# A change to a kernel

A Trainium2 kernel in raw Bass. Each change is traced through the code before it is run; then its result is given, and at the end why.

## The inputs

From the reference program:

~~~python
kernel_name = 'mk_conv_preact_d2_conv_nchw64_r2_238195'
~~~

The reference program's inputs, by name, type and shape:

~~~text
x: float32 [4, 32, 128, 128]
L0_conv_W_in: float32 [255, 32]
L0_conv_W_dw: float32 [85, 1, 3, 3]
L0_conv_fft_weight: float32 [85, 1, 1, 8, 5]
L0_conv_W_out: float32 [32, 85]
L1_conv_W_in: float32 [255, 32]
L1_conv_W_dw: float32 [85, 1, 3, 3]
L1_conv_fft_weight: float32 [85, 1, 1, 8, 5]
L1_conv_W_out: float32 [32, 85]
~~~

## The kernel

This version passes the check below.

~~~python
from contextlib import ExitStack
import numpy as np
import concourse.bass as bass
import concourse.mybir as mybir
F32 = mybir.dt.float32
F16 = mybir.dt.float16
I32 = mybir.dt.int32
ALU = mybir.AluOpType
ACT = mybir.ActivationFunctionType
AX = mybir.AxisListType
LAYERS = 2
B, C, H, W = 4, 32, 128, 128
HID = 85
P = 8
Q = 4
BW = W // Q
TH, TW = 16, 8
PIX = TH * TW
STRIPS = BW // TW
TPS = H // TH
TPI = STRIPS * TPS
LT = B * TPI
TILES = LAYERS * LT
ALL = LAYERS * B * STRIPS
SC = (H + 2) * TW
SW = H * TW
IW = H * BW
GC = Q * HID
XS = 16.0
WS = 32.0
BS = 256.0
US = 1 / 128
SS = XS * WS
EPS = 1e-5
HI, LO = 0, 1
LEAD = 3
DRAIN = 4
WARM = 40
KH = P * (P // 2 + 1)
A, BB, T = range(3)
KINDS = 3
GROUPS = [((HI, 0, HI), (HI, 1, HI)),
          ((HI, 0, LO), (HI, 1, LO)),
          ((LO, 0, HI), (LO, 1, HI)),
          ((HI, -1, HI), (HI, -1, LO))]
PASSES = [(A, -1), (A, 0), (A, 1), (BB, -1), (BB, 0), (BB, 1), (T, -1)]
NPASS = len(PASSES)
ORDER = (0, 1, -1)
PROJECTIONS = 3
TAPS = 11
PLACED = PROJECTIONS + TAPS
PAIRS_HI = [(k, q) for k in (0, 1, 3) for q in range(Q)]
PAIRS_LO = [(2, q) for q in range(Q)]
THIRDS = [(k, q) for q in range(Q) for k in range(3)]
FIRST_LOADS = [(PAIRS_HI[i::3], PAIRS_LO[i::3], THIRDS[i::3]) for i in range(3)]
STATS = [(0, 0), (0, 1), (0, 2), (1, 0), (0, 3), (1, 1), (1, 2), (1, 3)]
GATHER = {2: 23, 3: 36, 4: 55, 5: 68, 6: 100, 7: 132}
GATHER[1] = 0
READ, AGGREGATE = 2, 5
def build(nc, x_in, edges_in, w_raw, w_fft, w_out, basis, inverse, eye32, fold, sums, y_out):
    ctx = ExitStack()
    with ctx:
        def sb(name, shape, dt=F32):
            return ctx.enter_context(nc.sbuf_tensor(name, shape, dt))
        def sem(name):
            return ctx.enter_context(nc.semaphore(name))
        x = sb("x", [128, B, H, BW])
        edge = [sb(f"edge{i}", [128, B, 2, H]) for i in range(LAYERS)]
        out_edge = sb("out_edge", [128, 2, H])
        xn = sb("xn", [128, H, TW + 2])
        parts = [sb(f"parts{i}", [128, 2, 3, SC], F16) for i in range(2)]
        stack = [sb(f"stack{i}", [128, KINDS, Q, SC], F16) for i in range(2)]
        yo = [sb(f"yo{i}", [128, SW]) for i in range(2)]
        bas = sb("bas", [128, 2, 128], F16)
        inv = sb("inv", [128, 2, 128], F16)
        id32 = sb("id32", [128, 128])
        fold_sb = sb("fold_sb", [KH, 128])
        raw = [sb(f"raw{i}", [128, 12 * HID]) for i in range(LAYERS)]
        win = [r[:, 0:3 * HID] for r in raw]
        wdw = [r[:, 3 * HID:] for r in raw]
        fft = [sb(f"fft{i}", [KH, HID]) for i in range(LAYERS)]
        vh = sb("vh", [128, 9, HID], F16)
        vl = sb("vl", [128, 9, HID], F16)
        wh = sb("wh", [128, 3 * HID], F16)
        wl = sb("wl", [128, 3 * HID], F16)
        amax = sb("amax", [128, LAYERS, 3])
        top = sb("top", [3, LAYERS])
        spread = sb("spread", [3, LAYERS, 3])
        ones = sb("ones", [3, 128])
        tops = sb("tops", [128, LAYERS, 2])
        p2 = sb("p2", [128, LAYERS, 2])
        ip2 = sb("ip2", [128, LAYERS, 2])
        cw = [sb(f"cw{i}", [128, NPASS, HID], F16) for i in range(LAYERS)]
        pw = [sb(f"pw{i}", [128, 2, HID], F16) for i in range(LAYERS)]
        weff = [sb(f"weff{i}", [128, HID]) for i in range(LAYERS)]
        wo = [sb(f"wo{i}", [HID, C]) for i in range(LAYERS)]
        gsc = [sb(f"gsc{i}", [128, 1]) for i in range(LAYERS)]
        osc = [sb(f"osc{i}", [128, 1]) for i in range(LAYERS)]
        st = [sb(f"st{i}", [128, 2 * STRIPS, 6]) for i in range(LAYERS)]
        gathered = sb("gathered", [128, Q, 2 * STRIPS * 6])
        inside = sb("inside", [128, 2])
        mv = sb("mv", [128, len(STATS), 2])
        ve = sb("ve", [128, 1])
        power = sb("power", [128, 1])
        nr = sb("nr", [128, 3])
        rstd = sb("rstd", [128, len(STATS)])
        rstd_edge = sb("rstd_edge", [128, len(STATS), 2])
        table = sb("table", [128, 1])
        uh = sb("uh", [128, 2, GC], F16)
        ul = sb("ul", [128, 2, GC], F16)
        g = sb("g", [128, 2, GC])
        y32 = sb("y32", [128, 2, GC])
        yh = sb("yh", [128, 2, GC], F16)
        yl = sb("yl", [128, 2, GC], F16)
        f = sb("f", [128, 2, GC])
        ft = sb("ft", [HID, 4, Q, 128])
        def bank(name):
            return ctx.enter_context(nc.psum_tensor(name, [128, 512], F32))
        ps_s = [bank("ps_s0"), bank("ps_s1")]
        ps_u = [bank("ps_u0"), bank("ps_u1")]
        ps_g, ps_z, ps_ft, ps_o = (bank(n) for n in ("ps_g", "ps_z", "ps_ft", "ps_o"))
        s_id = sem("s_id")
        s_basis = sem("s_basis")
        s_fold_in = sem("s_fold_in")
        s_w = [sem(f"s_w{i}") for i in range(LAYERS)]
        s_wo = sem("s_wo")
        s_x0 = [sem(f"s_x0_{i}") for i in range(STRIPS)]
        s_x = [sem(f"s_x{i}") for i in range(B)]
        s_edge_in = [sem(f"s_edge_in{i}") for i in range(2)]
        s_zero = sem("s_zero")
        s_amax = sem("s_amax")
        s_turned = sem("s_turned")
        s_spread = sem("s_spread")
        s_top = sem("s_top")
        s_fold = sem("s_fold")
        s_weff = sem("s_weff")
        s_chain = sem("s_chain")
        s_ready = sem("s_ready")
        s_scaled = sem("s_scaled")
        s_merged = sem("s_merged")
        s_wh = sem("s_wh")
        s_wl = sem("s_wl")
        s_vh = sem("s_vh")
        s_vl = sem("s_vl")
        s_table = sem("s_table")
        s_st = sem("s_st")
        s_sent = sem("s_sent")
        s_gathered = sem("s_gathered")
        s_mv = sem("s_mv")
        s_var = sem("s_var")
        s_root = sem("s_root")
        s_power = sem("s_power")
        s_nr1 = sem("s_nr1")
        s_nr2 = sem("s_nr2")
        s_rstd = sem("s_rstd")
        s_norm = sem("s_norm")
        s_cleared = sem("s_cleared")
        s_out_edge = sem("s_out_edge")
        s_edge = sem("s_edge")
        s_xn = sem("s_xn")
        s_xh = sem("s_xh")
        s_xl = sem("s_xl")
        s_stk = [[sem(f"s_stk_{kind}{i}") for kind in ("pairs", "thirds")] for i in range(2)]
        s_first = [[sem(f"s_first_{kind}_{i}") for kind in ("pairs", "thirds")] for i in ("act", "pool")]
        s_u = sem("s_u")
        s_uh = sem("s_uh")
        s_ul = sem("s_ul")
        s_z = sem("s_z")
        s_y = sem("s_y")
        s_yh = sem("s_yh")
        s_yl = sem("s_yl")
        s_gate = sem("s_gate")
        s_gelu = sem("s_gelu")
        s_s = sem("s_s")
        s_f = sem("s_f")
        s_ftp = sem("s_ftp")
        s_ft = sem("s_ft")
        s_o = sem("s_o")
        s_res = sem("s_res")
        s_out = [sem(f"s_out{i}") for i in range(2)]
        block = ctx.enter_context(nc.Block())
        def need(eng, semaphore, value):
            if value > 0:
                eng.wait_ge(semaphore, value)
        def steps():
            return range(-LEAD, TILES + DRAIN)
        def live(i, offset):
            return 0 <= i + offset < TILES
        def layer(tile):
            return tile // LT
        def place(strip):
            return strip // (B * STRIPS), strip // STRIPS % B, strip % STRIPS
        def staged(i, parts_of_a_strip):
            if i < 0:
                at = 2 * (i + LEAD)
                return 1, [p for p in parts_of_a_strip.values() if at <= p < at + 2 or i == -1 and p > at]
            strip, at = i // TPS + 2, i % TPS
            return strip, [parts_of_a_strip[at]] if at in parts_of_a_strip and strip < ALL else []
        def norms(strip):
            return strip + 1 + 2 * (strip // STRIPS) + (1 if strip % STRIPS < STRIPS - 1 else 2)
        def load_pair(eng, strip, load, loaded):
            k, q = load
            (part, dx, _), (part2, dx2, _) = GROUPS[k]
            src = parts[strip % 2][C * q:C * q + C, part, dx + 1:dx2 + 2, :]
            if dx2 == dx:
                src = src.broadcast_to([C, 2, SC])
            eng.dma_start(stack[strip % 2][C * k:C * k + C, A:BB + 1, q, :], src).then_inc(loaded, 16)
        def load_third(eng, strip, load, loaded):
            k, q = load
            eng.dma_start(stack[strip % 2][C * k:C * k + C, T, q, 0:SC - TW * k],
                          parts[strip % 2][C * q:C * q + C, LO, 0, TW * k:SC]).then_inc(loaded, 16)
        def load_strip(eng, strip, loads, loaded):
            hi, lo, thirds = loads
            need(eng, s_s, (strip - 1) * TPS)
            for k in (0, 1, 3):
                _, (_, dx, _) = GROUPS[k]
                eng.wait_ge(s_xh, 3 * strip + ORDER.index(dx) + 1)
                for load in hi:
                    if load[0] == k:
                        load_pair(eng, strip, load, loaded[0])
            eng.wait_ge(s_xl, 3 * strip + ORDER.index(1) + 1)
            for load in lo:
                load_pair(eng, strip, load, loaded[0])
            eng.wait_ge(s_xl, 3 * strip + ORDER.index(-1) + 1)
            for load in thirds:
                load_third(eng, strip, load, loaded[1])
        def store(sp, strip):
            at = (strip - B * STRIPS) * SW
            sp.wait_ge(s_res, (strip + 1) * TPS // 2)
            sp.dma_start(y_out[:, at:at + SW], yo[strip % 2][:, :]).then_inc(s_out[strip % 2], 16)
        @block.sync
        def _(sp):
            def load_image(b):
                sp.dma_start(x[:, b, :, :].rearrange("p r w -> p (r w)"),
                             x_in[:, b * IW:(b + 1) * IW]).then_inc(s_x[b], 16)
            for k in range(STRIPS):
                rows = H // STRIPS
                sp.dma_start(x[:, 0, rows * k:rows * k + rows, :].rearrange("p r w -> p (r w)"),
                             x_in[:, rows * BW * k:rows * BW * (k + 1)]).then_inc(s_x0[k], 16)
            sp.dma_start(edge[0][:, 0, :, :], edges_in[:, 0, :, :]).then_inc(s_edge_in[0], 16)
            sp.dma_start(bas[:, :, :], basis).then_inc(s_basis, 16)
            sp.dma_start(inv[:, :, :], inverse).then_inc(s_basis, 16)
            for l in range(LAYERS):
                sp.dma_start(wo[l][:, :], w_out[l]).then_inc(s_wo, 16)
            sp.dma_start(raw[1][:, :], w_raw[1]).then_inc(s_w[1], 16)
            sp.dma_start(fft[1][:, :], w_fft[1]).then_inc(s_w[1], 16)
            load_image(1)
            load_strip(sp, 0, FIRST_LOADS[0], s_stk[0])
            sp.dma_start(edge[0][:, 1:B, :, :], edges_in[:, 1:B, :, :]).then_inc(s_edge_in[1], 16)
            load_image(2)
            for strip in range(1, ALL):
                load_strip(sp, strip, (PAIRS_HI, PAIRS_LO, THIRDS), s_stk[strip % 2])
                if strip == 1:
                    load_image(3)
                if strip >= B * STRIPS + 2:
                    store(sp, strip - 2)
            for strip in (ALL - 2, ALL - 1):
                store(sp, strip)
            for parity in s_out:
                sp.wait_ge(parity, 16 * B * STRIPS // 2)
        @block.tensor
        def _(pe):
            mm = nc.tensor.matmul
            pe.wait_ge(s_id, 16)
            for l in range(LAYERS):
                pe.wait_ge(s_amax, l + 1)
                nc.tensor.transpose(ps_g[0:3, 128 * l:128 * l + 128], amax[:, l, :], id32[:, :]).then_inc(s_turned, 1)
                if l == 0:
                    pe.wait_ge(s_fold_in, 16)
                mm(ps_u[l][:, 0:HID], fold_sb[:, :], fft[l][:, :], start=True, stop=True).then_inc(s_fold, 1)
                pe.wait_ge(s_spread, l + 1)
                mm(ps_z[:, 4 * l:4 * l + 3], ones[:, :], spread[:, l, :], start=True, stop=True).then_inc(s_top, 1)
            pe.wait_ge(s_basis, 32)
            pe.wait_ge(s_wo, 16 * LAYERS)
            pe.wait_ge(s_xh, len(ORDER))
            for k in range(WARM):
                mm(ps_ft[:, 0:256], bas[:, 0, :], inv[:, :, :].rearrange("p a n -> p (a n)"), start=True, stop=True)
            def pixels(kind, i, q, dy, rows=128):
                at = TW * (1 + TH * (i % TPS) + dy)
                return stack[(i // TPS) % 2][0:rows, kind, q, at:at + PIX]
            def conv(i, q):
                w = cw[layer(i)]
                for m, (kind, dy) in enumerate(PASSES):
                    rows = 3 * C if kind == T else 128
                    mm(ps_s[i % 2][:, HID * q:HID * (q + 1)], pixels(kind, i, q, dy, rows), w[0:rows, m, :],
                       start=(q == 0 and m == 0), stop=False)
            def project(bank, which, i, bands):
                for q in bands:
                    t = mm(bank[:, HID * q:HID * (q + 1)], pixels(A, i, q, 0), pw[layer(i)][:, which, :],
                           start=(q == 0), stop=(q == Q - 1))
                return t
            def stacks_loaded(strip, kind):
                def count(loads):
                    return 16 * (len(loads[0] + loads[1]), len(loads[2]))[kind]
                usual = count((PAIRS_HI, PAIRS_LO, THIRDS))
                less = 0 if strip % 2 else usual - count(FIRST_LOADS[0])
                pe.wait_ge(s_stk[strip % 2][kind], (strip // 2 + 1) * usual - less)
                if strip == 0:
                    for k in (1, 2):
                        pe.wait_ge(s_first[k - 1][kind], count(FIRST_LOADS[k]))
            for i in steps():
                if live(i, 0):
                    need(pe, s_f, i - 1)
                    if i % TPS == 0:
                        stacks_loaded(i // TPS, 1)
                    if i % LT == 0:
                        pe.wait_ge(s_ready, PLACED * (layer(i) + 1))
                    conv(i, 0)
                if live(i, -2):
                    k = i % 2
                    need(pe, s_f, i - 1)
                    need(pe, s_ft, i - 2)
                    for q in range(Q):
                        t = nc.tensor.transpose(ps_ft[0:HID, q * 128:(q + 1) * 128],
                                                f[:, k, HID * q:HID * (q + 1)], id32[:, :])
                    t.then_inc(s_ftp, 1)
                if live(i, -4) and i % 2 == 0:
                    k = (i - 4) % 4
                    need(pe, s_ft, i - 2)
                    need(pe, s_res, (i - 4) // 2)
                    for q in range(Q):
                        o = mm(ps_o[C * q:C * q + C, 0:256], wo[layer(i - 4)][:, :], ft[:, k:k + 2, q, :],
                               start=True, stop=True)
                    o.then_inc(s_o, 1)
                if live(i, 0):
                    need(pe, s_gelu, i)
                    project(ps_g, 1, i, range(Q // 2))
                    conv(i, 1)
                if live(i, 3):
                    if (i + 3) % TPS == 0:
                        stacks_loaded((i + 3) // TPS, 0)
                    if (i + 3) % LT == 0:
                        pe.wait_ge(s_ready, PLACED * layer(i + 3) + PROJECTIONS)
                        pe.wait_ge(s_weff, LAYERS)
                    need(pe, s_uh, i + 2)
                    need(pe, s_ul, i + 2)
                    project(ps_u[(i + 3) % 2], 0, i + 3, range(Q)).then_inc(s_u, 1)
                if live(i, 0):
                    project(ps_g, 1, i, range(Q // 2, Q)).then_inc(s_gate, 1)
                    conv(i, 2)
                if live(i, 2):
                    k = i % 2
                    need(pe, s_uh, i + 3)
                    need(pe, s_y, i + 2)
                    mm(ps_z[:, 0:GC], bas[:, 0, :], uh[:, k, :], start=True, stop=False)
                    mm(ps_z[:, 0:GC], bas[:, 1, :], uh[:, k, :], start=False, stop=False)
                    need(pe, s_ul, i + 3)
                    mm(ps_z[:, 0:GC], bas[:, 0, :], ul[:, k, :], start=False, stop=True).then_inc(s_z, 1)
                if live(i, 0):
                    conv(i, 3)
                    s, k = ps_s[i % 2], i % 2
                    need(pe, s_yh, i + 1)
                    mm(s[:, 0:GC], inv[:, 0, :], yh[:, k, :], start=False, stop=False)
                    mm(s[:, 0:GC], inv[:, 1, :], yh[:, k, :], start=False, stop=False)
                    need(pe, s_yl, i + 1)
                    mm(s[:, 0:GC], inv[:, 0, :], yl[:, k, :], start=False, stop=True).then_inc(s_s, 1)
        @block.scalar
        def _(act):
            act.dma_start(raw[0][:, :], w_raw[0]).then_inc(s_w[0], 16)
            act.dma_start(fft[0][:, :], w_fft[0]).then_inc(s_w[0], 16)
            act.dma_start(id32[:, :], eye32).then_inc(s_id, 16)
            act.dma_start(fold_sb[:, :], fold).then_inc(s_fold_in, 16)
            def hi_of_projection(l):
                act.wait_ge(s_scaled, l + 1)
                need(act, s_ready, PLACED * l)
                need(act, s_wl, l)
                nc.scalar.activation(wh[:, :], win[l], ACT.Copy).then_inc(s_wh, 1)
            def hi_of_taps(l):
                act.wait_ge(s_merged, l + 1)
                need(act, s_vl, l)
                nc.scalar.activation(vh[:, :, :].rearrange("p t o -> p (t o)"), wdw[l], ACT.Copy).then_inc(s_vh, 1)
            def rows(group):
                return slice(C * group, C * group + C)
            def projection(l, k):
                act.wait_ge(s_wh, l + 1)
                act.wait_ge(s_wl, l + 1)
                w = (wh, wl, wh)[k]
                nc.scalar.activation(pw[l][rows(k), :, :], w[rows(k), HID:3 * HID].rearrange("p (a o) -> p a o", a=2),
                                     ACT.Copy).then_inc(s_ready, 1)
            def taps(l, kind, k):
                act.wait_ge(s_vh, l + 1)
                act.wait_ge(s_vl, l + 1)
                _, dx, part = GROUPS[k][kind]
                nc.scalar.activation(cw[l][rows(k), 3 * kind:3 * kind + 3, :], (vh, vl)[part][rows(k), dx + 1::3, :],
                                     ACT.Copy).then_inc(s_ready, 1)
            def third(l, k):
                act.wait_ge(s_vh, l + 1)
                nc.scalar.activation(cw[l][rows(k), 6, :], vh[rows(k), 3 * k, :], ACT.Copy).then_inc(s_ready, 1)
            def placing(l, n):
                if n < PROJECTIONS:
                    projection(l, n)
                elif n < PROJECTIONS + 8:
                    taps(l, (n - PROJECTIONS) // 4, (n - PROJECTIONS) % 4)
                else:
                    third(l, n - PROJECTIONS - 8)
            def hi_part(strip, dx):
                act.wait_ge(s_xn, norms(strip))
                if dx == ORDER[0]:
                    need(act, s_s, (strip - 2) * TPS + 1)
                nc.scalar.activation(
                    parts[strip % 2][:, HI, 1 + dx, TW:TW + SW].rearrange("p (r w) -> p r w", w=TW),
                    xn[:, :, 1 + dx:1 + dx + TW], ACT.Copy).then_inc(s_xh, 1)
            act.wait_ge(s_table, 1)
            nc.scalar.activation(table[:, :], table[:, :], ACT.Gelu)
            act.wait_ge(s_zero, 4 + LAYERS)
            hi_of_projection(0)
            hi_of_taps(0)
            for n in range(PLACED):
                placing(0, n)
            for dx in ORDER:
                hi_part(0, dx)
            load_strip(act, 0, FIRST_LOADS[1], s_first[0])
            for i in steps():
                if i < 0:
                    for part in staged(i, {1: 1, 3: 3, 5: 5})[1]:
                        hi_part(1, ORDER[part // 2])
                if live(i, -2):
                    need(act, s_ftp, i - 1)
                    need(act, s_o, (i - 6) // 2 + 1)
                    nc.scalar.activation(ft[:, (i - 2) % 4, :, :].rearrange("p q n -> p (q n)"), ps_ft[0:HID, 0:Q * 128],
                                         ACT.Copy).then_inc(s_ft, 1)
                if live(i, 3):
                    k = (i + 3) % 2
                    need(act, s_u, i + 4)
                    need(act, s_z, i + 2)
                    nc.scalar.activation(uh[:, k, :], ps_u[k][:, 0:GC], ACT.Copy, scale=US).then_inc(s_uh, 1)
                if live(i, 0):
                    need(act, s_gate, i + 1)
                    need(act, s_f, i - 1)
                    nc.scalar.activation(g[:, i % 2, :], ps_g[:, 0:GC], ACT.Gelu,
                                         scale=gsc[layer(i)][:, 0:1]).then_inc(s_gelu, 1)
                if live(i, 2):
                    need(act, s_y, i + 3)
                    need(act, s_s, i + 1)
                    nc.scalar.activation(yh[:, i % 2, :], y32[:, i % 2, :], ACT.Copy).then_inc(s_yh, 1)
                strip, mine = staged(i, {1: 1, 3: 3, 5: 5})
                if i >= 0:
                    for part in mine:
                        hi_part(strip, ORDER[part // 2])
                if i == 40:
                    hi_of_projection(1)
                if i == 48:
                    hi_of_taps(1)
                if 64 <= i < LT - 8 and i % TPS in (0, TPS - 1):
                    placing(1, 2 * (i // TPS - 8) + (i % TPS == TPS - 1))
        @block.gpsimd
        def _(pool):
            nc.gpsimd.memset(power[:, :], -0.5).then_inc(s_power, 1)
            pool.wait_ge(s_power, 1)
            nc.gpsimd.memset(edge[1][:, :, :, :], 0.0).then_inc(s_cleared, 1)
            def send(e):
                l, b = STATS[e]
                pool.wait_ge(s_st, e + 1)
                pool.dma_start(sums[e], st[l][:, :, :].rearrange("p a b -> p (a b)")).then_inc(s_sent, 16)
            def gather(e):
                pool.wait_ge(s_sent, 16 * (e + 1))
                need(pool, s_mv, e)
                for q in range(Q):
                    pool.dma_start(gathered[C * q:C * q + C, :, :],
                                   sums[e].rearrange("(q c) n -> c q n", q=Q)).then_inc(s_gathered, 16)
            def root(e):
                pool.wait_ge(s_var, e + 1)
                nc.gpsimd.tensor_tensor(nr[:, 0:1], ve[:, :], power[:, :], ALU.pow).then_inc(s_root, 1)
            def edge_out(b, side):
                strip = STRIPS * b + (STRIPS - 1) * side
                pool.wait_ge(s_res, (strip + 1) * TPS // 2)
                need(pool, s_edge, 16 * (2 * b + side - 1))
                nc.gpsimd.tensor_copy(out_edge[:, side, :], x[:, b, :, (BW - 1) * side]).then_inc(s_out_edge, 1)
            def edge_across(b, side):
                pool.wait_ge(s_out_edge, 2 * b + side + 1)
                if side:
                    dst, src = edge[1][C:128, b, 0, :], out_edge[0:128 - C, 1, :]
                else:
                    pool.wait_ge(s_cleared, 1)
                    dst, src = edge[1][0:128 - C, b, 1, :], out_edge[C:128, 0, :]
                pool.dma_start(dst, src).then_inc(s_edge, 16)
            send(0)
            gather(0)
            root(0)
            load_strip(pool, 0, FIRST_LOADS[2], s_first[1])
            for i in steps():
                if live(i, 2):
                    k = i % 2
                    need(pool, s_s, i + 1)
                    need(pool, s_yh, i + 3)
                    nc.gpsimd.tensor_tensor(yl[:, k, :], y32[:, k, :], yh[:, k, :], ALU.subtract).then_inc(s_yl, 1)
                for e, at in GATHER.items():
                    if i == at:
                        send(e)
                    if i == at + READ:
                        gather(e)
                    if i == at + AGGREGATE + 1:
                        root(e)
                strip = (i - 4) // TPS - 1
                if 0 <= strip < B * STRIPS and strip % STRIPS in (0, STRIPS - 1):
                    b, side = strip // STRIPS, strip % STRIPS // (STRIPS - 1)
                    if i % TPS == 4:
                        edge_out(b, side)
                    if i % TPS == 5:
                        edge_across(b, side)
        @block.vector
        def _(dve):
            links = [0]
            v = nc.vector
            def link(ins):
                links[0] += 1
                ins.then_inc(s_chain, 1)
                dve.wait_ge(s_chain, links[0])
            def maxima(l):
                dve.wait_ge(s_w[l], 32)
                for k, (rows, w) in enumerate(((128, win[l]), (128, wdw[l]), (KH, fft[l][:, :]))):
                    last = v.tensor_reduce(amax[0:rows, l, k:k + 1], w, AX.X, ALU.max, apply_absolute_value=True)
                last.then_inc(s_amax, 1)
            def turned(l):
                dve.wait_ge(s_turned, l + 1)
                link(v.tensor_reduce(top[:, l:l + 1], ps_g[0:3, 128 * l:128 * l + 128], AX.X, ALU.max))
                dve.wait_ge(s_id, 16)
                v.tensor_scalar(spread[:, l, :], id32[0:3, 0:3], top[:, l:l + 1], None, ALU.mult).then_inc(s_spread, 1)
            def scales(l):
                dve.wait_ge(s_top, l + 1)
                every = ps_z[:, 4 * l:4 * l + 3]
                v.tensor_scalar(tops[:, l, 0:1], every[:, 0:1], 1e-30, None, ALU.max)
                link(v.tensor_reduce(tops[:, l, 1:2], every[:, 1:3], AX.X, ALU.max))
                link(v.tensor_scalar(tops[:, l, 1:2], tops[:, l, 1:2], 1e-30, None, ALU.max))
                link(v.tensor_scalar(p2[:, l, :].bitcast(I32), tops[:, l, :].bitcast(I32), 0x7F800000, None,
                                     ALU.bitwise_and))
                link(v.reciprocal(ip2[:, l, :], p2[:, l, :]))
                v.tensor_scalar(gsc[l][:, :], p2[:, l, 0:1], 1.0 / SS, None, ALU.mult)
                v.tensor_scalar(osc[l][:, :], p2[:, l, 0:1], p2[:, l, 1:2], 1.0 / SS, ALU.mult, ALU.mult)
            def scale(l):
                v.tensor_scalar(win[l], win[l], ip2[:, l, 0:1], WS, ALU.mult, ALU.mult).then_inc(s_scaled, 1)
            def merge(l):
                taps = wdw[l].rearrange("p (t o) -> p t o", t=9)
                dve.wait_ge(s_scaled, l + 1)
                v.scalar_tensor_tensor(taps, taps, ip2[:, l, 1:2],
                                       win[l][:, None, 0:HID].broadcast_to([128, 9, HID]),
                                       ALU.mult, ALU.mult).then_inc(s_merged, 1)
            def lo_of_projection(l):
                dve.wait_ge(s_wh, l + 1)
                need(dve, s_ready, PLACED * l)
                v.tensor_tensor(wl[:, :], win[l], wh[:, :], ALU.subtract).then_inc(s_wl, 1)
            def lo_of_taps(l):
                dve.wait_ge(s_vh, l + 1)
                v.tensor_tensor(vl[:, :, :], wdw[l].rearrange("p (t o) -> p t o", t=9), vh[:, :, :],
                                ALU.subtract).then_inc(s_vl, 1)
            def spectrum(l):
                dve.wait_ge(s_fold, l + 1)
                v.tensor_scalar(weff[l][:, :], ps_u[l][:, 0:HID], ip2[:, l, 1:2], 1.0 / (BS * BS * US),
                                ALU.mult, ALU.mult).then_inc(s_weff, 1)
            def image_stats(b, n):
                rows = H // (2 * STRIPS)
                e = STATS.index((0, b))
                if b == 0:
                    dve.wait_ge(s_x0[n // 2], 16)
                elif n == 0:
                    dve.wait_ge(s_x[b], 16)
                    dve.wait_ge(s_sent, 16 * (STATS.index((0, b - 1)) + 1))
                last = v.bn_stats(st[0][:, n, :], x[:, b, rows * n:rows * n + rows, :].rearrange("p r w -> p (r w)"))
                if n == 2 * STRIPS - 1:
                    last.then_inc(s_st, 1)
            def strip_stats(strip):
                _, b, k = place(strip)
                if k == 0 and b > 0:
                    dve.wait_ge(s_sent, 16 * (STATS.index((1, b - 1)) + 1))
                for h in range(2):
                    row = H // 2 * h
                    last = v.bn_stats(st[1][:, 2 * k + h, :], x[:, b, row:row + H // 2, TW * k:TW * k + TW])
                if k == STRIPS - 1:
                    last.then_inc(s_st, 1)
            def aggregate(e):
                dve.wait_ge(s_gathered, 16 * Q * (e + 1))
                v.bn_aggr(mv[:, e, :], gathered[:, :, :].rearrange("p a b -> p (a b)")).then_inc(s_mv, 1)
            def variance(e):
                dve.wait_ge(s_mv, e + 1)
                v.tensor_scalar(ve[:, :], mv[:, e, 1:2], EPS, None, ALU.add).then_inc(s_var, 1)
            def refine(e):
                dve.wait_ge(s_root, e + 1)
                v.tensor_scalar(nr[:, 1:2], nr[:, 0:1], nr[:, 0:1], ve[:, 0:1], ALU.mult, ALU.mult).then_inc(s_nr1, 1)
            def refine_more(e):
                dve.wait_ge(s_nr1, e + 1)
                v.tensor_scalar(nr[:, 2:3], nr[:, 1:2], -0.5, 1.5, ALU.mult, ALU.add).then_inc(s_nr2, 1)
            def inverse_root(e):
                dve.wait_ge(s_nr2, e + 1)
                v.tensor_scalar(rstd[:, e:e + 1], nr[:, 2:3], nr[:, 0:1], XS, ALU.mult, ALU.mult).then_inc(s_rstd, 1)
            def edge_root(e):
                dve.wait_ge(s_rstd, e + 1)
                v.tensor_scalar(rstd_edge[:, e, :], inside[:, :], rstd[:, e:e + 1], None, ALU.mult).then_inc(s_norm, 1)
            NORMALIZING = [aggregate, variance, refine, refine_more, inverse_root, edge_root]
            def norm(strip):
                l, b, k = place(strip)
                e = STATS.index((l, b))
                dve.wait_ge(s_norm, e + 1)
                need(dve, s_xl, 3 * strip)
                left, right = (1 if k == 0 else 0), TW + (1 if k == STRIPS - 1 else 2)
                v.tensor_scalar(xn[:, :, left:right], x[:, b, :, TW * k + left - 1:TW * k + right - 1],
                                mv[:, e, 0:1], rstd[:, e:e + 1], ALU.subtract, ALU.mult).then_inc(s_xn, 1)
                if k in (0, STRIPS - 1):
                    if l == 0:
                        dve.wait_ge(s_edge_in[min(b, 1)], 16)
                    else:
                        dve.wait_ge(s_edge, 16 * 2 * (b + 1))
                    side = 0 if k == 0 else 1
                    v.tensor_scalar(xn[:, :, (TW + 1) * side], edge[l][:, b, side, :],
                                    mv[:, e, 0:1], rstd_edge[:, e, side:side + 1],
                                    ALU.subtract, ALU.mult).then_inc(s_xn, 1)
            def lo_part(strip, dx):
                dve.wait_ge(s_xn, norms(strip))
                dve.wait_ge(s_xh, 3 * strip + ORDER.index(dx) + 1)
                part = parts[strip % 2][:, :, 1 + dx, TW:TW + SW].rearrange("p a (r w) -> p a r w", w=TW)
                v.tensor_tensor(part[:, LO], xn[:, :, 1 + dx:1 + dx + TW], part[:, HI],
                                ALU.subtract).then_inc(s_xl, 1)
            v.memset(table[:, :], 0.0).then_inc(s_table, 1)
            v.memset(ones[:, :], 1.0)
            link(v.memset(amax[:, :, :], 0.0))
            for i in range(2):
                v.memset(parts[i][:, :, :, 0:TW], 0.0).then_inc(s_zero, 1)
                v.memset(parts[i][:, :, :, SC - TW:SC], 0.0).then_inc(s_zero, 1)
            for l in range(LAYERS):
                v.memset(pw[l][:, :, :], 0.0).then_inc(s_zero, 1)
            link(v.memset(inside[:, :], 1.0))
            v.memset(inside[0:C, 0:1], 0.0)
            link(v.memset(inside[128 - C:128, 1:2], 0.0))
            maxima(0)
            for n, between in enumerate((None, None, lambda: turned(0), None, lambda: scales(0), lambda: scale(0),
                                         None, None)):
                if between:
                    between()
                image_stats(0, n)
            merge(0)
            spectrum(0)
            lo_of_projection(0)
            lo_of_taps(0)
            maxima(1)
            turned(1)
            scales(1)
            spectrum(1)
            for piece in NORMALIZING:
                piece(0)
            norm(0)
            for dx in ORDER:
                lo_part(0, dx)
            for n in range(2 * STRIPS):
                image_stats(1, n)
            for i in steps():
                if live(i, -1):
                    k = (i - 1) % 2
                    need(dve, s_s, i)
                    need(dve, s_gelu, i)
                    need(dve, s_ftp, i - 2)
                    v.tensor_tensor(f[:, k, :], ps_s[k][:, 0:GC], g[:, k, :], ALU.mult).then_inc(s_f, 1)
                if live(i, -5) and i % 2 == 1:
                    tile = i - 5
                    l, b, k = place(tile // TPS)
                    row = TH * (tile % TPS)
                    need(dve, s_o, tile // 2 + 1)
                    if l == LAYERS - 1 and tile % TPS == 0:
                        need(dve, s_out[k % 2], 16 * ((tile // TPS - B * STRIPS) // 2))
                    xv = x[:, b, row:row + 2 * TH, TW * k:TW * k + TW]
                    staging = yo[k % 2][:, TW * row:TW * (row + 2 * TH)].rearrange("p (r w) -> p r w", w=TW)
                    v.scalar_tensor_tensor(xv if l + 1 < LAYERS else staging,
                                           ps_o[:, 0:256].rearrange("p (r w) -> p r w", w=TW),
                                           osc[l][:, 0:1], xv, ALU.mult, ALU.add).then_inc(s_res, 1)
                    if l + 1 < LAYERS and i % TPS == 3:
                        dve.wait_ge(s_res, tile // 2 + 1)
                        strip_stats(tile // TPS)
                strip, mine = staged(i, {0: 0, 2: 2, 4: 4, 6: 6})
                for part in mine:
                    if part == 0:
                        norm(strip)
                    else:
                        lo_part(strip, ORDER[part // 2 - 1])
                if live(i, 3):
                    k = (i + 3) % 2
                    need(dve, s_uh, i + 4)
                    need(dve, s_z, i + 2)
                    v.scalar_tensor_tensor(ul[:, k, :], ps_u[k][:, 0:GC], US, uh[:, k, :],
                                           ALU.mult, ALU.subtract).then_inc(s_ul, 1)
                if live(i, 2):
                    k = i % 2
                    need(dve, s_z, i + 3)
                    need(dve, s_yl, i + 1)
                    v.tensor_tensor(y32[:, k, :].rearrange("p (q o) -> p q o", q=Q),
                                    ps_z[:, 0:GC].rearrange("p (q o) -> p q o", q=Q),
                                    weff[layer(i + 2)][:, None, :].broadcast_to([128, Q, HID]),
                                    ALU.mult).then_inc(s_y, 1)
                for b in (2, 3):
                    at = i - TPI * (b - 2)
                    if at in (1, 5, 7, 9, 13, 15, 17, 21):
                        image_stats(b, (1, 5, 7, 9, 13, 15, 17, 21).index(at))
                for e, at in GATHER.items():
                    if 0 <= i - at - AGGREGATE < len(NORMALIZING):
                        NORMALIZING[i - at - AGGREGATE](e)
                for piece, at in ((scale, 39), (merge, 47), (lo_of_projection, 55), (lo_of_taps, 63)):
                    if i == at:
                        piece(1)
def fourier():
    yy, xx = np.meshgrid(np.arange(P), np.arange(P), indexing="ij")
    comps, sources, seen = [], [], set()
    for kh in range(P):
        for kw in range(P // 2 + 1):
            if (kh, kw) in seen:
                continue
            mirror = ((-kh) % P, (-kw) % P)
            seen |= {(kh, kw), mirror}
            theta = 2 * np.pi * (kh * yy + kw * xx) / P
            src = [(kh, kw), mirror] if kw in (0, P // 2) else [(kh, kw)]
            if mirror == (kh, kw):
                comps.append(np.cos(theta) / P)
                sources.append(src[:1])
            else:
                for wave in (np.cos(theta), np.sin(theta)):
                    comps.append(wave * np.sqrt(2) / P)
                    sources.append(src)
    assert len(comps) == P * P
    return np.stack([c.reshape(-1) for c in comps], 1), sources
def constants():
    basis, sources = fourier()
    full = np.zeros((PIX, PIX))
    for pix in range(PIX):
        r, c = divmod(pix, TW)
        full[pix, (r // P) * P * P:(r // P + 1) * P * P] = basis[(r % P) * P + c]
    full *= BS
    def split(m):
        hi = m.astype(np.float16)
        return hi, (m - hi.astype(np.float64)).astype(np.float16)
    fold = np.zeros((KH, 128), np.float32)
    for k, src in enumerate(sources):
        for kh, kw in src:
            fold[kh * (P // 2 + 1) + kw, [k, P * P + k]] += 1.0 / len(src)
    return {"basis": np.stack(split(full), 1), "inverse": np.stack(split(full.T), 1), "eye32": np.eye(128, dtype=np.float32),
            "fold": fold}
def kernel(**inputs):
    import concourse.bacc as bacc
    from concourse.bass_utils import run_bass_kernel_spmd
    x = np.asarray(inputs["x"]).reshape(B, C, H, Q, BW).transpose(3, 1, 0, 2, 4)
    edges = np.zeros((Q, C, B, 2, H), x.dtype)
    edges[1:, :, :, 0] = x[:-1, ..., -1]
    edges[:-1, :, :, 1] = x[1:, ..., 0]
    arrays = {"x": np.ascontiguousarray(x).reshape(Q * C, B * IW), "edges": edges.reshape(Q * C, B, 2, H)}
    for l in range(LAYERS):
        raw = {k: np.asarray(inputs[f"L{l}_conv_{k}"]) for k in ("W_in", "W_dw", "fft_weight", "W_out")}
        w_in = np.tile(raw["W_in"].T, (Q, 1))
        w_dw = np.broadcast_to(raw["W_dw"].reshape(HID, 9).T.reshape(9 * HID), (Q * C, 9 * HID))
        arrays[f"w_raw{l}"] = np.ascontiguousarray(np.concatenate([w_in, w_dw], 1))
        arrays[f"w_fft{l}"] = np.ascontiguousarray(raw["fft_weight"].reshape(HID, -1).T)
        arrays[f"w_out{l}"] = np.ascontiguousarray(raw["W_out"].T)
    arrays.update(constants())
    nc = bacc.Bacc("TRN2", target_bir_lowering=False, num_devices=1)
    ap = {k: nc.dram_tensor("in_" + k, a.shape, mybir.dt.from_np(a.dtype), kind="ExternalInput").ap()
          for k, a in arrays.items()}
    y = nc.dram_tensor("out_y", (Q * C, B * IW), F32, kind="ExternalOutput").ap()
    sums = [nc.dram_tensor(f"sums{e}", (128, 2 * STRIPS * 6), F32, kind="Internal").ap() for e in range(len(STATS))]
    per_layer = [[ap[f"{k}{l}"] for l in range(LAYERS)] for k in ("w_raw", "w_fft", "w_out")]
    build(nc, ap["x"], ap["edges"], *per_layer, ap["basis"], ap["inverse"], ap["eye32"], ap["fold"], sums, y)
    got = run_bass_kernel_spmd(nc, [{"in_" + k: a for k, a in arrays.items()}], core_ids=[0])
    y = got.results[0]["out_y"].reshape(Q, C, B, STRIPS, H, TW)
    return np.ascontiguousarray(y.transpose(2, 1, 4, 0, 3, 5)).reshape(B, C, H, W)
~~~

## The check

Each version is built for the chip and then run in the instruction-level simulator with its race detector on. The run must end, and the outputs must be finite and agree with the reference within bounds. A version can fail by a data race, a semaphore race, a deadlock, NaN or inf, wrong values, a read of memory that it has not written, or a refusal by the build. The simulator fills memory that was never written with NaN and refuses most reads of bytes that still belong to an earlier tile. The race detector takes semaphore waits and drains, with what follows from them, as order. Queue order serves between TensorE's matmuls and transposes, except in the row-tile case below; on another engine it does not order a compute instruction's write after an earlier compute instruction's read, whatever the distance. It also counts as data races, when nothing orders them, two engines on one PSUM bank and 32-partition quadrant, reads included; two matmuls from different row tiles of one tiling mode into one bank and quadrant; and two Pool instructions in which different Q7 cores both read or both write the same 16 partitions, the cores being counted from each operand's start partition. A wait on an engine's compute instruction covers its earlier compute instructions. Most reads of SBUF or PSUM bytes last written under another tensor's name are refused, padding included.

## Change 1, to the kernel above

~~~diff
--- before.py
+++ after.py
@@ -35,6 +35,7 @@
 HI, LO = 0, 1
 LEAD = 3
 DRAIN = 4
+AHEAD = LEAD + 2
 WARM = 40
 KH = P * (P // 2 + 1)
 A, BB, T = range(3)
@@ -108,7 +109,7 @@
         table = sb("table", [128, 1])
         uh = sb("uh", [128, 2, GC], F16)
         ul = sb("ul", [128, 2, GC], F16)
-        g = sb("g", [128, 2, GC])
+        g = sb("g", [128, AHEAD, GC])
         y32 = sb("y32", [128, 2, GC])
         yh = sb("yh", [128, 2, GC], F16)
         yl = sb("yl", [128, 2, GC], F16)
@@ -117,8 +118,10 @@
         def bank(name):
             return ctx.enter_context(nc.psum_tensor(name, [128, 512], F32))
         ps_s = [bank("ps_s0"), bank("ps_s1")]
-        ps_u = [bank("ps_u0"), bank("ps_u1")]
-        ps_g, ps_z, ps_ft, ps_o = (bank(n) for n in ("ps_g", "ps_z", "ps_ft", "ps_o"))
+        ps_z, ps_ft, ps_o = (bank(n) for n in ("ps_z", "ps_ft", "ps_o"))
+        ps_ug = ctx.enter_context(nc.psum_tensor("ps_ug", [128, 1024], F32))
+        halves = ps_ug[:, :].rearrange("p (h n) -> p h n", h=2)[:, :, 0:4 * HID].rearrange("p h (q a o) -> p a h q o", q=2, a=2)
+        ps_u, ps_g = halves[:, 0], halves[:, 1]
         s_id = sem("s_id")
         s_basis = sem("s_basis")
         s_fold_in = sem("s_fold_in")
@@ -169,7 +172,6 @@
         s_y = sem("s_y")
         s_yh = sem("s_yh")
         s_yl = sem("s_yl")
-        s_gate = sem("s_gate")
         s_gelu = sem("s_gelu")
         s_s = sem("s_s")
         s_f = sem("s_f")
@@ -264,10 +266,10 @@
             pe.wait_ge(s_id, 16)
             for l in range(LAYERS):
                 pe.wait_ge(s_amax, l + 1)
-                nc.tensor.transpose(ps_g[0:3, 128 * l:128 * l + 128], amax[:, l, :], id32[:, :]).then_inc(s_turned, 1)
+                nc.tensor.transpose(ps_o[0:3, 128 * l:128 * l + 128], amax[:, l, :], id32[:, :]).then_inc(s_turned, 1)
                 if l == 0:
                     pe.wait_ge(s_fold_in, 16)
-                mm(ps_u[l][:, 0:HID], fold_sb[:, :], fft[l][:, :], start=True, stop=True).then_inc(s_fold, 1)
+                mm(ps_ug[:, HID * l:HID * l + HID], fold_sb[:, :], fft[l][:, :], start=True, stop=True).then_inc(s_fold, 1)
                 pe.wait_ge(s_spread, l + 1)
                 mm(ps_z[:, 4 * l:4 * l + 3], ones[:, :], spread[:, l, :], start=True, stop=True).then_inc(s_top, 1)
             pe.wait_ge(s_basis, 32)
@@ -284,11 +286,12 @@
                     rows = 3 * C if kind == T else 128
                     mm(ps_s[i % 2][:, HID * q:HID * (q + 1)], pixels(kind, i, q, dy, rows), w[0:rows, m, :],
                        start=(q == 0 and m == 0), stop=False)
-            def project(bank, which, i, bands):
-                for q in bands:
-                    t = mm(bank[:, HID * q:HID * (q + 1)], pixels(A, i, q, 0), pw[layer(i)][:, which, :],
-                           start=(q == 0), stop=(q == Q - 1))
-                return t
+            def project(i):
+                for q in range(Q):
+                    at = 512 * (q // 2) + 2 * HID * (q % 2)
+                    t = mm(ps_ug[:, at:at + 2 * HID], pixels(A, i, q, 0), pw[layer(i)][:, :, :],
+                           start=(q % 2 == 0), stop=(q % 2 == 1))
+                t.then_inc(s_u, 1)
             def stacks_loaded(strip, kind):
                 def count(loads):
                     return 16 * (len(loads[0] + loads[1]), len(loads[2]))[kind]
@@ -323,8 +326,6 @@
                                start=True, stop=True)
                     o.then_inc(s_o, 1)
                 if live(i, 0):
-                    need(pe, s_gelu, i)
-                    project(ps_g, 1, i, range(Q // 2))
                     conv(i, 1)
                 if live(i, 3):
                     if (i + 3) % TPS == 0:
@@ -332,11 +333,10 @@
                     if (i + 3) % LT == 0:
                         pe.wait_ge(s_ready, PLACED * layer(i + 3) + PROJECTIONS)
                         pe.wait_ge(s_weff, LAYERS)
-                    need(pe, s_uh, i + 2)
-                    need(pe, s_ul, i + 2)
-                    project(ps_u[(i + 3) % 2], 0, i + 3, range(Q)).then_inc(s_u, 1)
+                    need(pe, s_ul, i + 3)
+                    need(pe, s_gelu, i + 3)
+                    project(i + 3)
                 if live(i, 0):
-                    project(ps_g, 1, i, range(Q // 2, Q)).then_inc(s_gate, 1)
                     conv(i, 2)
                 if live(i, 2):
                     k = i % 2
@@ -423,12 +423,11 @@
                     k = (i + 3) % 2
                     need(act, s_u, i + 4)
                     need(act, s_z, i + 2)
-                    nc.scalar.activation(uh[:, k, :], ps_u[k][:, 0:GC], ACT.Copy, scale=US).then_inc(s_uh, 1)
-                if live(i, 0):
-                    need(act, s_gate, i + 1)
-                    need(act, s_f, i - 1)
-                    nc.scalar.activation(g[:, i % 2, :], ps_g[:, 0:GC], ACT.Gelu,
-                                         scale=gsc[layer(i)][:, 0:1]).then_inc(s_gelu, 1)
+                    nc.scalar.activation(uh[:, k, :].rearrange("p (h q o) -> p h q o", h=2, q=2), ps_u, ACT.Copy,
+                                         scale=US).then_inc(s_uh, 1)
+                    need(act, s_f, i + 4 - AHEAD)
+                    nc.scalar.activation(g[:, (i + 3) % AHEAD, :].rearrange("p (h q o) -> p h q o", h=2, q=2), ps_g,
+                                         ACT.Gelu, scale=gsc[layer(i + 3)][:, 0:1]).then_inc(s_gelu, 1)
                 if live(i, 2):
                     need(act, s_y, i + 3)
                     need(act, s_s, i + 1)
@@ -513,7 +512,7 @@
                 last.then_inc(s_amax, 1)
             def turned(l):
                 dve.wait_ge(s_turned, l + 1)
-                link(v.tensor_reduce(top[:, l:l + 1], ps_g[0:3, 128 * l:128 * l + 128], AX.X, ALU.max))
+                link(v.tensor_reduce(top[:, l:l + 1], ps_o[0:3, 128 * l:128 * l + 128], AX.X, ALU.max))
                 dve.wait_ge(s_id, 16)
                 v.tensor_scalar(spread[:, l, :], id32[0:3, 0:3], top[:, l:l + 1], None, ALU.mult).then_inc(s_spread, 1)
             def scales(l):
@@ -545,7 +544,7 @@
                                 ALU.subtract).then_inc(s_vl, 1)
             def spectrum(l):
                 dve.wait_ge(s_fold, l + 1)
-                v.tensor_scalar(weff[l][:, :], ps_u[l][:, 0:HID], ip2[:, l, 1:2], 1.0 / (BS * BS * US),
+                v.tensor_scalar(weff[l][:, :], ps_ug[:, HID * l:HID * l + HID], ip2[:, l, 1:2], 1.0 / (BS * BS * US),
                                 ALU.mult, ALU.mult).then_inc(s_weff, 1)
             def image_stats(b, n):
                 rows = H // (2 * STRIPS)
@@ -647,7 +646,7 @@
                     need(dve, s_s, i)
                     need(dve, s_gelu, i)
                     need(dve, s_ftp, i - 2)
-                    v.tensor_tensor(f[:, k, :], ps_s[k][:, 0:GC], g[:, k, :], ALU.mult).then_inc(s_f, 1)
+                    v.tensor_tensor(f[:, k, :], ps_s[k][:, 0:GC], g[:, (i - 1) % AHEAD, :], ALU.mult).then_inc(s_f, 1)
                 if live(i, -5) and i % 2 == 1:
                     tile = i - 5
                     l, b, k = place(tile // TPS)
@@ -673,7 +672,8 @@
                     k = (i + 3) % 2
                     need(dve, s_uh, i + 4)
                     need(dve, s_z, i + 2)
-                    v.scalar_tensor_tensor(ul[:, k, :], ps_u[k][:, 0:GC], US, uh[:, k, :],
+                    v.scalar_tensor_tensor(ul[:, k, :].rearrange("p (h q o) -> p h q o", h=2, q=2), ps_u, US,
+                                           uh[:, k, :].rearrange("p (h q o) -> p h q o", h=2, q=2),
                                            ALU.mult, ALU.subtract).then_inc(s_ul, 1)
                 if live(i, 2):
                     k = i % 2
~~~

### Trace

1. Hunks in order.
- `AHEAD = LEAD + 2` is 5.
- `g` goes from 2 slots to 5.
- `ps_u0`, `ps_u1` and `ps_g` become one `ps_ug` of [128, 1024] fp32. Views `ps_u` and `ps_g` are cut from it.
- `s_gate` goes.
- The set-up transpose moves to `ps_o`. The fold matmuls move to `ps_ug` columns 0:85 and 85:170.
- `project(i)` writes u and gate together, 170 columns per band.
- PE drops both gate projections and the waits on `s_gelu` i, `s_uh` i+2 and `s_ul` i+2. `project(i + 3)` waits on `s_ul` and `s_gelu` at i+3.
- ACT runs Gelu of tile i+3 right behind `uh`, with `s_f` at i-1. The `s_gate` wait goes.
- DVE: `turned` reads `ps_o`, `spectrum` reads `ps_ug`, `f` reads `g` slot (i-1)%5, and `ul` reads the `ps_u` view.

2. Space. PSUM: two `ps_s`, `ps_z`, `ps_ft` and `ps_o` make five banks, and `ps_ug` takes 4096 bytes, two banks. That is seven of eight.
SBUF bytes per partition:
- x 65536, edges 8192, out_edge 1024, xn 5120, parts 24960, stack 49920, yo 8192: 162944.
- bas, inv, id32, fold 2048; raw 8160; fft 680; vh, vl, wh, wl 4080: 177912.
- amax to ip2 664; cw 2380; pw, weff, wo, gsc, osc 1632; st and gathered 1152; the small rest 192: 183932.
- uh, ul 2720; g 6800; y32 2720; yh, yl 2720; f 2720; ft 8192: 209804.
The limit is about 208 KiB, which leaves about 3,000. Rounding some sixty tensors up to 32 bytes adds under 1900, so it fits.

3. Is the layout right? `halves` splits 340 columns of each 512 as (q a o) = 2·2·85. `ps_u` element (h, q, o) sits at 512h + 170q + o, and `ps_g` sits 85 further on. `project` uses at = 0, 170, 512, 682 for q = 0..3, and `pw[layer(i)][:, :, :]` gives u then gate. Band 2h+q lands where the views read it. The widest range ends at 852, and no matmul crosses column 512. A three-dimensional moving operand with a flat output also occurs in the `wo` matmul, with matching element counts of 256.

4. Do the accumulate flags hold? q=0 starts bank 0 and q=1 follows with start False on columns 170:340. The bits there were cleared by q=0, so it overwrites. q=2 and q=3 repeat this in bank 1. The values are right.

5. Set-up in shared banks. Fold 1 writes bank 0 of `ps_ug` while `spectrum(0)` reads columns 0:85 of it. Could they meet? PE first passes `pe.wait_ge(s_amax, l + 1)` at 2. That increment is in `maxima(1)`, issued after `spectrum(0)` on DVE, and a wait covers earlier instructions. They are ordered.
`project(0)` follows `pe.wait_ge(s_weff, LAYERS)`, so both spectrum reads are done. In `ps_o`, the second transpose also sits behind `s_amax` 2, and the loop's `wo` matmuls sit behind `s_spread` 2, which follows `turned(1)`.

6. PE reuse of `ps_ug`. With t = i+3, `project(t)` waits for `s_ul` ≥ t and `s_gelu` ≥ t. At t=1 both are 1, so ul(0) and gelu(0) are finished, and uh(0) precedes gelu(0) on ACT. At t=128 and t=255 the same formula covers every reader of t-1. The PE write against readers is sound. The removed `s_uh` wait is implied by `s_gelu`.

7. Slots of `g`. Gelu(t) overwrites slot t%5, last read by f(t-5), whose increment makes `s_f` t-4. The wait is i+4-5 = t-4. At t=5 it needs `s_f` ≥ 1, which is f(0). DVE reads `g[:, (i - 1) % AHEAD, :]` after `s_gelu` ≥ i, which covers tile i-1. At t=255 it needs 251. Correct.

8. Can the new order stall? ACT at step i waits for `s_f` i-1, from f(i-2), which DVE issues at step i-1. That needs `s_s` i-1 from PE step i-2. PE at step i waits for `s_gelu` i+3, from ACT step i-1. Every wait looks back a step, and the prologue waits of 0 or less vanish in `need`. For project(3) at i=0, `s_gelu` 3 comes from ACT step -1. No cycle appears.

9. The readers of one tile against each other. ACT issues
`nc.scalar.activation(uh..., ps_u, ACT.Copy...).then_inc(s_uh, 1)`, then
`need(act, s_f, i + 4 - AHEAD)`, then Gelu reading `ps_g`. DVE does `need(dve, s_uh, i + 4)`, `need(dve, s_z, i + 2)` and reads `ps_u` for `ul`.
The two views interleave at 85 columns within the same two banks and span all 128 partitions. What orders gelu(t) against ul(t)?
- First trip, i=-3, t=0: ACT's `s_f` wait is for -4 and is skipped, so Gelu follows uh(0) at once. DVE waits for `s_uh` 1 and for `s_z` -1, which is skipped. Both are released by the end of uh(0).
- Middle, i=50, t=53: Gelu needs `s_f` 49. DVE's ul needs `s_uh` 54 and `s_z` 52. DVE's latest `s_gelu` wait is 50, while gelu(53) makes it 54. ACT waits on no `s_ul` at all. What it has from DVE by then comes from instructions before ul(53).
- Last, i=252, t=255: the same shape.
Nothing orders the pair. The Trainium skill's PSUM page says ScalarE and VectorE on one bank and quadrant collide even when both read and the columns are disjoint. The check counts that as a race. Before the change Gelu read its own bank.

10. Operand legality for that `ul`. One PSUM tensor input with steps 512, 170 and 1, the other in SBUF, output in SBUF: one PSUM input, as VectorE allows. Three free dimensions fit a three-dimensional pattern if the partition is not counted. The Trainium skill does not settle that count for this instruction, so a small risk of refusal stays.

11. Weighing. Layout, flags, slots, counts and space hold. The Gelu read of `ps_g` against the `ul` read of `ps_u` is unordered on every tile, from t=0 on, in both banks and all four quadrants. The detector should report it as a PSUM bank conflict in the prologue. A build refusal over the pattern rank is the weaker alternative. The forecast is a data race.

Verdict before the run: it fails with a data race (chance of passing: 4 in 100).

### Result

The version was refused by the build.

~~~text
AssertionError: scalar_tensor_tensor: in0 lowers to [[1024, 128], [512, 2], [170, 2], [1, 85]], which has 3 free dimensions of more than one element; the compiler back end takes at most two besides the partition dimension (contiguous dimensions merge: slice or rearrange the operand so that they do, or issue one scalar_tensor_tensor per outer index) (the compiler back end: "ScalarTensorTensor instruction requires 2D or 3D inputs")
  line 754, in kernel: build(nc, ap["x"], ap["edges"], *per_layer, ap["basis"], ap["inverse"], ap["eye32"], ap["fold"], sums, y)
  line 500, in build: @block.vector
  line 675, in _: v.scalar_tensor_tensor(ul[:, k, :].rearrange("p (h q o) -> p h q o", h=2, q=2), ps_u, US,
~~~

## Trying a fix

Step 10 left this count open: `in0` is the `ps_u` view, whose free steps 512, 170 and 1 cannot merge, and the limit is two. One instruction per half `h` supplies that. The race of step 9 lies behind it, so `ul` must wait for `s_gelu` at i + 4.

~~~diff
--- before.py
+++ after.py
@@ -671,9 +671,12 @@
                 if live(i, 3):
                     k = (i + 3) % 2
-                    need(dve, s_uh, i + 4)
+                    need(dve, s_gelu, i + 4)
                     need(dve, s_z, i + 2)
-                    v.scalar_tensor_tensor(ul[:, k, :].rearrange("p (h q o) -> p h q o", h=2, q=2), ps_u, US,
-                                           uh[:, k, :].rearrange("p (h q o) -> p h q o", h=2, q=2),
-                                           ALU.mult, ALU.subtract).then_inc(s_ul, 1)
+                    for h in range(2):
+                        half = slice(2 * HID * h, 2 * HID * (h + 1))
+                        last = v.scalar_tensor_tensor(ul[:, k, half].rearrange("p (q o) -> p q o", q=2), ps_u[:, h], US,
+                                                      uh[:, k, half].rearrange("p (q o) -> p q o", q=2),
+                                                      ALU.mult, ALU.subtract)
+                    last.then_inc(s_ul, 1)
                 if live(i, 2):
                     k = i % 2
~~~

Each `ps_u[:, h]` has two free dimensions, 170 by 2 and 1 by 85, and the second half's increment keeps `s_ul` at one per tile. Waiting for Gelu of the same tile also covers `uh` and separates the bank readers. That Gelu needs only `s_f` i-1 from an earlier DVE step, so no cycle appears. The three-dimensional ScalarE reads remain the main risk of refusal. Chance of passing: 87 in 100.

The patched version passed the check.

The run confirms two instructions per tile with one `s_ul` increment; the patched version was not run on a chip. The patch cures refusal and race, and gives up `ul` overlapping its tile's Gelu; the new wait was not tested alone. Letting Gelu wait for `s_ul` was another place. "needs only `s_f` i-1" is false: at i = -3 ACT first waits for `s_xn` from that DVE step, whose `norm` precedes `ul`.

## Why change 1 failed

The rule comes from the message: `scalar_tensor_tensor` takes at most two unmerged free dimensions. Before the change `ul` read `ps_u[k][:, 0:GC]`, one contiguous run, so the limit never mattered.

The second rule is the bank rule of step 9: ScalarE and VectorE need an order on a shared bank and quadrant, reads included. A separate `ps_g` bank gave that protection before.

On a chip. The build refuses this version, so no program exists and nothing reaches a chip.

The trace in hindsight. Step 10 went wrong. It wrote that three free dimensions "fit a three-dimensional pattern if the partition is not counted", left that count open and ranked the refusal as a small risk. The message states the limit for this instruction. The passing kernel's other `scalar_tensor_tensor` calls, in `merge` and the residual add, use at most two, a hint against assuming a third was legal. Step 11 then forecast a data race, and the build refused first.

Step 2 miscounts `amax` to `ip2`: they take 616 bytes, not 664, so the total is 209756 and leaves about 3,100. It still fits. Step 8's "Every wait looks back a step" is false: `need(act, s_u, i + 4)` waits for the `project(i + 3)` of the same step. That makes no cycle, since the waits of PE up to that projection look back.

Step 9's missing order between Gelu and `ul` stands in the printed code, but no run reported it, since the build stopped first. The patched version does not have it: `need(dve, s_gelu, i + 4)` puts `ul` after that tile's Gelu.

To carry over. When a change re-cuts a view that feeds `scalar_tensor_tensor`, write out each tensor input's step and count pairs, merge the contiguous ones, and allow at most two free dimensions of more than one element. Where a third remains, slice or rearrange so that dimensions merge, or issue one instruction per outer index and put the increment on the last. Where the new views share a PSUM bank and quadrant, order their readers on different engines too.
